# A change to a kernel

A Trainium2 kernel in raw Bass. Each change is traced through the code before it is run; then its result is given, and at the end why.

## The inputs

From the reference program:

~~~python
kernel_name = 'mk_seq_postln_d4_jaxref_r8_ce08e7'
~~~

The reference program's inputs, by name, type and shape:

~~~text
L0_attn_x: float32 [4, 1024, 128]
L0_attn_W_in: float32 [128, 128]
L0_attn_W_router: float32 [4, 128]
L0_attn_W_kv: float32 [256, 128]
L0_attn_W_beta: float32 [128, 128]
L0_attn_b_beta: float32 [4, 32]
L0_attn_W_q: float32 [32, 128]
L0_attn_W_out: float32 [128, 32]
L0_ffn_cn_w1: float32 [128, 128]
L0_ffn_cn_b1: float32 [128]
L0_ffn_cn_w2: float32 [128, 64]
L0_ffn_cn_b2: float32 [64]
L0_ffn_cn_w3: float32 [64, 32]
L0_ffn_cn_b3: float32 [32]
L0_ffn_cn_w4: float32 [32, 1]
L0_ffn_cn_b4: float32 [1]
L0_ffn_gc_w1: float32 [128, 64]
L0_ffn_gc_b1: float32 [64]
L0_ffn_gc_w2: float32 [64, 32]
L0_ffn_gc_b2: float32 [32]
L0_ffn_gc_w3: float32 [32, 1]
L0_ffn_gc_b3: float32 [1]
L0_ffn_adaptive_range: float32 [1]
L1_attn_pre_norm_w: float32 [128]
L1_attn_conv_w: float32 [128, 1, 4]
L1_attn_conv_b: float32 [128]
L1_attn_w_a: float32 [128, 128]
L1_attn_w_i: float32 [128, 128]
L1_attn_w_v: float32 [128, 128]
L1_attn_out_proj_w: float32 [128, 128]
L1_attn_decay_bias: float32 [128]
L1_attn_ffn_norm_w: float32 [128]
L1_attn_w_gate_up: float32 [1024, 128]
L1_attn_w_down: float32 [128, 512]
L1_ffn_weights: float32 [128, 128]
L1_ffn_scale: float32 [128]
L1_ffn_bias: float32 [128]
L2_attn_W_in: float32 [128, 136]
L2_attn_b_in: float32 [136]
L2_attn_W_g: float32 [136, 8]
L2_attn_b_g: float32 [8]
L2_attn_W_out: float32 [136, 128]
L2_attn_b_out: float32 [128]
L2_ffn_w_gate: float32 [352, 128]
L2_ffn_w_up: float32 [352, 128]
L2_ffn_w_down: float32 [128, 352]
L3_attn_ln1_w: float32 [2, 128]
L3_attn_ln2_w: float32 [2, 128]
L3_attn_x_maa: float32 [2, 128]
L3_attn_w_maa: float32 [2, 128]
L3_attn_k_maa: float32 [2, 128]
L3_attn_v_maa: float32 [2, 128]
L3_attn_r_maa: float32 [2, 128]
L3_attn_g_maa: float32 [2, 128]
L3_attn_tm_w1: float32 [2, 128, 160]
L3_attn_tm_w2: float32 [2, 5, 32, 128]
L3_attn_td_w1: float32 [2, 128, 64]
L3_attn_td_w2: float32 [2, 64, 128]
L3_attn_time_decay: float32 [2, 2, 64]
L3_attn_time_first: float32 [2, 2, 64]
L3_attn_Wr: float32 [2, 128, 128]
L3_attn_Wk: float32 [2, 128, 128]
L3_attn_Wv: float32 [2, 128, 128]
L3_attn_Wo: float32 [2, 128, 128]
L3_attn_Wg: float32 [2, 128, 128]
L3_attn_gn_w: float32 [2, 128]
L3_attn_gn_b: float32 [2, 128]
L3_attn_ck_maa: float32 [2, 128]
L3_attn_cr_maa: float32 [2, 128]
L3_attn_cWk: float32 [2, 128, 384]
L3_attn_cWv: float32 [2, 384, 128]
L3_attn_cWr: float32 [2, 128, 128]
L3_attn_ln_out_w: float32 [128]
L3_ffn_Wqkv: float32 [6, 128, 3072]
L3_ffn_q_scale: float32 [6, 64]
L3_ffn_k_scale: float32 [6, 64]
L3_ffn_Wo: float32 [6, 1024, 128]
L3_ffn_ln_g: float32 [6, 128]
L3_ffn_ln_b: float32 [6, 128]
L3_ffn_W1: float32 [6, 128, 682]
L3_ffn_b1: float32 [6, 682]
L3_ffn_W2: float32 [6, 341, 128]
L3_ffn_b2: float32 [6, 128]
~~~

## The kernel

This version passes the check below. Parts that the changes do not touch are left out, as marked.

~~~python
from contextlib import ExitStack
import numpy as np
import concourse.bass as bass
import concourse.mybir as mybir
F32 = mybir.dt.float32
U32 = mybir.dt.uint32
ALU = mybir.AluOpType
ACT = mybir.ActivationFunctionType
AX = mybir.AxisListType.X
P = 128
BATCH, SEQ = 4, 1024
TOK = BATCH * SEQ
# ... lines 13 to 22 left out
class Engine:
    def __init__(self, name, eng, sems, known, found):
        self.name, self.eng, self.sems, self.known, self.found = name, eng, sems, known, found
        self.layer, self.n, self.loops = None, 0, {}
    def enter(self, layer, bias=0):
        self.layer, self.n = layer, bias
# ... lines 29 to 41 left out
    def loaded(self, label=None):
        self.n += 15
        return self.did(label)[0], 16
    def last(self):
        return self._value(self.layer, self.name, tuple(self.loops), self.n, 0, None)
    def after(self, *label, back=0, of=None, layer=None):
        key = (layer or self.layer, *label)
        if self.known is None:
            return self.sems[layer or self.layer, self.name], 1
        return self._value(*self.known.at[key], back, of)
    def _value(self, layer, name, loops, n, back, of):
# ... lines 53 to 55 left out
        if back:
            of = of or loops[-1]
            n -= back * self.known.per[layer, name, of][0]
# ... lines 59 to 94 left out
STEPS = 32
# ... lines 96 to 102 left out
LAYERS = ["cells", "coupling", "recurrence", "binary", "scan", "fp4", "rwkv", "entry", "local", "exit"]
# ... lines 104 to 182 left out
class Core:
    def __init__(self, nc, ctx, ins, out, places, known, found, layers):
# ... lines 185 to 187 left out
        self.sems.update({(a, e): ctx.enter_context(nc.semaphore(f"{a}_{e}_landed"))
                          for a in ("entry", "local", "exit") for e in STREAMS})
# ... lines 190 to 198 left out
        self.dram = ins
# ... lines 200 to 213 left out
    def w(self, layer, name, a=0, n=None):
# ... lines 215 to 217 left out
    def fill(self, e, ring, implied=False):
# ... lines 219 to 224 left out
        elif ring.per_turn is not None:
            e.eng.wait_ge(*e.after("drained", ring.name, ring.phase, k - n + ring.per_turn, back=1))
# ... lines 227 to 238 left out
    def norm_pe(self, e, tag, src, sq, ready, centre=True, mean="mean"):
        if centre:
            for t in range(TILES):
                e.eng.wait_ge(*e.after(*ready, t))
                self.product(e, self.to_dve, [(self.c(mean), src[:, tok(t)])])
# ... lines 244 to 246 left out
    def norm_act(self, e, tag, src, sq, ready, eps, centre=True):
        for t in range(TILES):
# ... lines 249 to 252 left out
            self.nc.scalar.activation(sq[:, tok(t)], src[:, tok(t)], ACT.Square).then_inc(*e.did((tag, "squares", t)))
# ... lines 254 to 262 left out
    def norm_dve(self, e, tag, src, sq, dst, ready, scale=None, centre=True):
        if centre:
            for t in range(TILES):
                e.eng.wait_ge(*e.after(*ready, t))
                bank, label = self.drain(e, self.to_dve)
                self.nc.vector.tensor_tensor(src[:, tok(t)], src[:, tok(t)], bank, ALU.subtract).then_inc(
                    *e.did(label))
                e.found.at[(e.layer, tag, "centred", t)] = e.found.at[(e.layer, *label)]
        for t in range(TILES):
            e.eng.wait_ge(*e.after(tag, "rstd", t))
            if scale is None:
                self.nc.vector.tensor_tensor(dst[:, tok(t)], src[:, tok(t)], sq[:, tok(t)], ALU.mult).then_inc(
                    *e.did((tag, "x", t)))
            else:
                self.nc.vector.scalar_tensor_tensor(dst[:, tok(t)], src[:, tok(t)], scale, sq[:, tok(t)],
# ... lines 278 to 280 left out
    def begin(self, e, layer, bias=0):
        before = "setup" if layer == self.layers[0] else self.layers[self.layers.index(layer) - 1]
# ... lines 283 to 294 left out
    st = core.b[7]
# ... lines 296 to 308 left out
def cells_tensor(core, e):
# ... lines 310 to 357 left out
    with e.turns("time", SEQ // STEPS):
        for s in range(STEPS):
            at = lambda x, h: x[:, h * HALF:(h + 1) * HALF]
            pe.wait_ge(*(e.after("kS", s - 1) if s else e.after("kS", STEPS - 1, back=1)))
# ... lines 362 to 364 left out
            for h in range(PARTS):
                pe.wait_ge(*(e.after("kT", s - 1, h) if s else e.after("kT", STEPS - 1, h, back=1)))
# ... lines 367 to 369 left out
            if s > 0:
                pe.wait_ge(*e.after("S", s - 1, PARTS - 1))
                if s == 1:
                    pe.wait_ge(*e.after("qd_c"))
                    pe.wait_ge(*e.after("out", back=1))
                nc.tensor.matmul(out_bank[:, (s - 1) * 4:s * 4], u["S"][s % 2], u["qd_c"][:, (s - 1) * 4:s * 4],
                                 start=True, stop=True, skip_group_check=True).then_inc(*e.did(("Sq", s - 1)))
            if s + 1 < STEPS:
                if s >= 1:
                    pe.wait_ge(*e.after("outer", s - 1, PARTS - 1))
                else:
                    pe.wait_ge(*e.after("outer", STEPS - 1, PARTS - 1, back=1))
                if (s + 1) % 4 == 0:
                    pe.wait_ge(*e.after("xrep", (s + 1) // 4, back=1))
                values(s + 1, ("v", s + 1))
            g, m = (s // 4 - 1) % G, s % 4
            if m == 0:
                pe.wait_ge(*e.after("xrep", g, back=int(s < 4)))
                pe.wait_ge(*e.after("beta", (g - 2) % G, back=int(s < 8)))
# ... lines 389 to 411 left out
def cells_scalar(core, e):
# ... lines 413 to 430 left out
    def repeat_x(g, start, label, turn=None):
        src = u["xp"][:, start:start + TOK].rearrange("p (b t) -> p t b", b=BATCH)
        src = src[:, 0:4, :] if turn is None else src[:, bass.ds(turn * STEPS, 4), :]
        nc.scalar.activation(u["xrep"][:, 4 * g:4 * g + 4, :].rearrange("p s (b j) -> p s b j", b=BATCH),
                             src.unsqueeze(3).broadcast_to([P, 4, BATCH, 32]), ACT.Copy).then_inc(*e.did(label))
# ... lines 436 to 442 left out
    with e.turns("time", SEQ // STEPS) as turn:
        for s in range(STEPS):
# ... lines 445 to 453 left out
            if s % 4 == 0:
                g = (s // 4 - 2) % G
                act.wait_ge(*e.after("bS", 4 * g + 3, back=int(s < 8)))
                act.wait_ge(*e.after("logits", g, back=int(s < 4)))
# ... lines 458 to 467 left out
def cells_vector(core, e):
# ... lines 469 to 494 left out
    for h in range(2):
        bank, label = core.drain(e, core.to_dve)
        qd = u["qd"][:, 0:TOK].rearrange("p (t b) -> p t b", b=BATCH)[:, h * TILE:(h + 1) * TILE, :]
        tt(qd, bank.unsqueeze(2).broadcast_to([P, TILE, BATCH]),
           core.c("own_seq").unsqueeze(1).broadcast_to([P, TILE, BATCH]), ALU.mult).then_inc(*e.did(label))
# ... lines 500 to 522 left out
    tt(lg, lg, row[0].unsqueeze(1).broadcast_to([P, BLK, SEQ]), ALU.subtract).then_inc(*e.did("lmax"))
# ... lines 524 to 539 left out
    tt(wt, wt, row[0].unsqueeze(1).broadcast_to([P, BLK, SEQ]), ALU.mult).then_inc(*e.did())
# ... lines 541 to 548 left out
    tt(wt, wt, row[1].unsqueeze(1).broadcast_to([P, BLK, SEQ]), ALU.mult).then_inc(*e.did())
# ... lines 550 to 557 left out
    def spread(v, s, h):
        return v[:, NB * h:NB * h + NB, s].unsqueeze(2).broadcast_to([P, NB, NST])
    cut = lambda a, h: a[:, h * HALF:(h + 1) * HALF].rearrange("p (n i) -> p n i", n=NB)
    with e.turns("time", SEQ // STEPS) as turn:
# ... lines 562 to 565 left out
        dve.wait_ge(*e.after("aS", STEPS - 1, back=1))
# ... lines 567 to 571 left out
        dve.wait_ge(*e.after("Sq", STEPS - 1, back=1))
        nc.vector.tensor_scalar(u["qd_c"], u["qd"][:, bass.ds(turn * (STEPS * BATCH), STEPS * BATCH)], 1.0, None,
                                ALU.mult).then_inc(*e.did("qd_c"))
        for s in range(STEPS):
# ... lines 576 to 588 left out
            for h in range(PARTS):
# ... lines 590 to 592 left out
                elif s == 0:
                    dve.wait_ge(*e.after("Sq", STEPS - 2, back=1))
# ... lines 595 to 630 left out
def cells_pool(core, e):
# ... lines 632 to 636 left out
    with e.turns("time", SEQ // STEPS) as turn:
        for s in range(STEPS):
            S = u["S"][s % 2]
            for h in range(PARTS):
                pool.wait_ge(*(e.after("S", s - 1, h) if s else e.after("S", STEPS - 1, h, back=1)))
            if s % 4 == 0:
                pool.wait_ge(*e.after("beta", s // 4, back=int(s // 4 < G - 2)))
            nc.gpsimd.tensor_tensor(u["bS"], S, u["beta"][:, s, :], ALU.mult).then_inc(*e.did(("bS", s)))
            by = lambda v: v[:, :, s].unsqueeze(2).broadcast_to([P, BLK, NST])
# ... lines 646 to 699 left out
def coupling_vector(core, e):
# ... lines 701 to 714 left out
    for c in range(CYCLES):
        src = b[5] if c else core.x
        for t in range(TILES):
# ... lines 718 to 724 left out
            nc.vector.tensor_tensor(b[5][:, tok(t)], b[4][:, tok(t)], src[:, tok(t)], ALU.add).then_inc(
# ... lines 726 to 793 left out
def recurrence_vector(core, e):
# ... lines 795 to 843 left out
    for s in range(BATCH):
# ... lines 845 to 864 left out
        tt(chunks(b[0], s), chunks(b[0], s), sm[:, 64:64 + n].unsqueeze(2).broadcast_to([P, n, CHUNK]),
# ... lines 866 to 978 left out
def round_fp4(core, e, tag, mag, sign, out, other, n, weights_of_sign=True):
# ... lines 980 to 983 left out
    scale, inverse = sm[:, 0:k], sm[:, 1024:1024 + k]
    blocks = lambda a: a.rearrange("p (k i) -> p k i", i=QBLK)
    spread = lambda a: a.unsqueeze(2).broadcast_to([P, k, QBLK])
# ... lines 987 to 991 left out
    nc.vector.reciprocal(inverse, scale).then_inc(*e.did())
    chain()
    tt(blocks(mag), blocks(mag), spread(inverse), ALU.mult).then_inc(*e.did())
# ... lines 995 to 1159 left out
RL, HS, WC = 2, 64, 16
# ... lines 1161 to 1179 left out
def rwkv_tensor(core, e):
# ... lines 1181 to 1184 left out
    for r in range(RL):
# ... lines 1186 to 1202 left out
        for d in range(WC):
            for t in range(TILES):
                pe.wait_ge(*e.after(f"{r}pair", d, t))
                n = (TILE // WC) * (WC - d)
                src = b[7][:, tok(t)] if d == 0 else b[7][:, tok(t)].rearrange("p (c s) -> p c s", s=WC)[:, :, d:WC]
                core.product(e, core.to_dve, [(core.c("block64"), src)], cols=n)
# ... lines 1209 to 1250 left out
def rwkv_scalar(core, e):
# ... lines 1252 to 1256 left out
    for r in range(RL):
# ... lines 1258 to 1295 left out
        for s in range(BATCH):
            for j in range(8):
# ... lines 1298 to 1301 left out
                nc.scalar.activation(m, bank[:, P:2 * P].unsqueeze(1).broadcast_to([P, PER_TILE, P]),
# ... lines 1303 to 1306 left out
                for half in range(2):
                    bank, label = core.drain(e, core.to_act)
                    src = bank.rearrange("p (c v) -> p c v", v=P)
                    dst = b[6 + s % 2][:, (j * 8 + half * 4) * HS:(j * 8 + half * 4 + 4) * HS].rearrange(
                        "p (c v) -> p c v", v=HS)
                    nc.scalar.activation(dst[0:64], src[0:64, :, 0:64], ACT.Copy).then_inc(*e.did())
                    nc.scalar.activation(dst[64:P], src[64:P, :, 64:P], ACT.Copy).then_inc(*e.did(label))
# ... lines 1314 to 1327 left out
def rwkv_vector(core, e):
# ... lines 1329 to 1345 left out
    for r in range(RL):
# ... lines 1347 to 1411 left out
        for s in range(BATCH):
            cs = C[:, seq(s)].rearrange("p (c s) -> p c s", s=WC)
            tt(T[:, seq(s)].rearrange("p (c s) -> p c s", s=WC), cs,
               cs[:, :, WC - 1:WC].broadcast_to([P, CH_SEQ, WC]), ALU.subtract).then_inc(*e.did((f"{r}toend", s)))
            alias((f"{r}pair_done", s), (f"{r}toend", s))
        nc.vector.tensor_copy(core.small2[:, 0:RCH].unsqueeze(2), ends).then_inc(*e.did(f"{r}ends"))
# ... lines 1418 to 1423 left out
        def masked(s, j):
            m = sm[:, (j % 2) * 1024:(j % 2 + 1) * 1024].rearrange("p (c v) -> p c v", c=PER_TILE)
            dve.wait_ge(*e.after(f"{r}vcopy", s, j))
            tt(m, m, core.c("own_chunk").unsqueeze(2).broadcast_to([P, PER_TILE, P]), ALU.mult).then_inc(
# ... lines 1428 to 1505 left out
DEPTH, HEADS, HEAD, WIN = 6, 16, 64, 32
GROUPS = HEADS // 4
SUBS = TILE // P
HALVES = SEQ // TILE
QUARTERS, QTOK = 4, SEQ // 4
# ... lines 1511 to 1515 left out
STREAMS = ("moved", "xs", "xs2", "wk", "wq", "vo", "ffn", "keys_out", "keys_in", "queries_out", "queries_in",
# ... lines 1517 to 1535 left out
def local_layout(i):
    out = {"qk": [], "vo": [], "ffn": [], "scale": []}
    n = HEADS * HEAD
    for d in range(DEPTH):
        g = lambda k: i["L3_ffn_" + k][d]
        qkv = g("Wqkv")
        units = lambda a: a.reshape(P, GROUPS, 4, 2, 32).transpose(0, 1, 3, 2, 4).reshape(P, -1)
# ... lines 1543 to 1556 left out
class Work:
# ... lines 1558 to 1562 left out
    def fill(self, e, *name):
# ... lines 1564 to 1566 left out
        if e.known is not None:
# ... lines 1568 to 1570 left out
            elif e.loops:
                again = max(m for m in range(len(order)) if m % n == k % n)
                e.eng.wait_ge(*e.after("freed", *order[again], back=1))
        return self.banks[k % n]
def local_buffers(core):
    b = core.b
    cut = lambda a, at, n: a[:, at:at + n]
    units = lambda a, n: a.rearrange("p (g u t) -> p g u t", u=2, t=n)
    even = core.wbuf[0]
    return dict(
        Z=b[8], Q=[units(cut(b[1], n * 2048, 2048), QTOK) for n in range(2)],
        K=[units(cut(a, 0, 2304), WIN + QTOK) for a in (b[2], b[0])],
        norms=cut(b[3], 0, 2048).rearrange("p (n g t) -> p n g t", n=2, t=QTOK),
        vo=cut(b[3], 2048, 2048).rearrange("p (r c) -> p r c", r=4),
        table=[cut(b[4], n * SEQ, SEQ) for n in range(4)],
        prob=[cut(b[5], n * 1024, 1024).rearrange("p (c k) -> p c k", c=HEADS) for n in range(2)],
        probT=[cut(b[5], (2 + n) * 1024, 1024).rearrange("p (c w q) -> p c w q", c=HEADS, w=2) for n in range(2)],
        slots=[cut(b[6], n * TILE, TILE) for n in range(8)] + [cut(b[7], n * TILE, TILE) for n in range(4)],
        wk=cut(b[7], 2048, 1024), wq=cut(b[7], 3072, 1024),
        m=[cut(a, 2304, 1024) for a in (b[2], b[0])] + [cut(core.small, n * 1024, 1024) for n in range(2)],
        sq=[cut(a, 3328, TILE) for a in (b[2], b[0])] + [cut(even, 3584 + n * TILE, TILE) for n in range(2)],
        xs=cut(core.x, 0, SEQ), xs2=cut(core.x, SEQ, SEQ),
        fsq=[cut(core.x, 2 * SEQ + n * TILE, TILE) for n in range(2)],
        normed=[cut(core.x, 3 * SEQ + n * TILE, TILE) for n in range(2)],
        gelu=[cut(even, n * TILE, TILE) for n in range(3)], gated=[cut(even, 1536 + n * TILE, TILE) for n in range(3)],
        inverse=[cut(even, 3072 + n * QTOK, QTOK) for n in range(2)], attention=cut(b[2], 3840, QTOK),
        top=[cut(core.heads, 32 * n, 16) for n in range(2)], total=[cut(core.heads, 32 * n + 16, 16) for n in range(2)],
        scales=cut(core.heads, 64, 42), scale=cut(core.heads, 106, 6),
        pairs=[cut(b[6], n * 2048, 2048) for n in range(2)], folded=[cut(b[1], 2048, 2048), cut(b[5], 0, 2048)],
        score_banks=core.bank[3:5], value_banks=core.bank[5:7], out_bank=core.bank[7],
    )
NAMES = ("K", "Q")
def earlier(f):
    return (f - 1, {}) if f else (QUARTERS - 1, {"back": 1})
def ffn_w(core, name, a=0, n=None):
    at, m, rows = core.w_at["ffn"][name]
    return core.wbuf[1][0:rows, at + a:at + (m if n is None else a + n)]
def shifted_load(sp, dst, Z, start, n, first):
    skip = 1 if first else 0
    top = sp.dma_start(dst[0:64, :], Z[0:64, bass.ds(start, n)])
    low = sp.dma_start(dst[64:P, skip:n], Z[64:P, bass.ds(start - 1 + skip, n - skip)])
    return top, low
def entry_sync(core, e):
    sp, u, d_ = e.eng, local_buffers(core), core.dram
    for sem, n in e.everything(core.layers[core.layers.index("entry") - 1] if core.layers[0] != "entry" else "setup"):
        sp.wait_ge(sem, n)
    e.enter("entry")
    st = core.streams(e)
    for s in st.values():
        s.enter("entry")
    sp.dma_start(u["Z"][:, :], core.x[:, :]).then_inc(*st["moved"].loaded())
    sp.dma_start(d_["kept"], core.x[:, :]).then_inc(*st["moved"].loaded("moved"))
    sp.dma_start(core.heads[:, 64:106], d_["scale"]).then_inc(*e.loaded("weights"))
    sp.dma_start(core.b[4][:, :], d_["tables"]).then_inc(*st["ffn"].loaded("tables"))
    sp.dma_start(u["wk"], d_["qk"][0:P, 0:1024]).then_inc(*st["wk"].loaded("wk"))
    sp.dma_start(u["wq"], d_["qk"][0:P, 1024:2048]).then_inc(*st["wq"].loaded("wq"))
    for d in range(2):
        sp.dma_start(u["pairs"][d], d_["pairs"][d * P:d * P + P, :]).then_inc(*st[f"pair{d}"].loaded(("pair", d)))
    sp.wait_ge(*st["moved"].after("moved"))
    for q in range(2):
        top, low = shifted_load(sp, u["xs"][:, q * QTOK:(q + 1) * QTOK], u["Z"], q * QTOK, QTOK, q == 0)
        top.then_inc(*st["xs"].loaded())
        low.then_inc(*st["xs"].loaded("xs" if q else None))
    for name, n in (("K", 0), ("Q", 1)):
        norms_out_in(core, st, sp, e, name, 3)
    for d in range(DEPTH):
        sp.wait_ge(*e.after("folded", d, "scalar"))
        sp.wait_ge(*e.after("folded", d, "vector"))
        sp.dma_start(d_["vo"][d * P:d * P + P, :], u["folded"][d % 2]).then_inc(*st[f"fold{d % 2}"].loaded(("stored", d)))
        if d + 2 < DEPTH:
            sp.dma_start(u["pairs"][d % 2], d_["pairs"][(d + 2) * P:(d + 3) * P, :]).then_inc(
                *st[f"pair{d % 2}"].loaded(("pair", d + 2)))
    sp.wait_ge(*st["fold0"].after("stored", DEPTH - 2))
    sp.wait_ge(*st["fold1"].after("stored", DEPTH - 1))
    sp.dma_start(core.b[3][:, 2048:4096], d_["vo"][0:P, :]).then_inc(*st["vo"].loaded("vo"))
    for s in st.values():
        s.leave()
    e.leave()
def hold(core, e, sem, value):
    e.eng.wait_ge(sem, value)
    if e.loops:
        e.eng.sem_inc(core.sems["setup", "sync_steps"], 1)
def norms_out_in(core, st, sp, e, name, f):
    u, n = local_buffers(core), NAMES.index(name)
    kind = ("keys", "queries")[n]
# ... lines 1656 to 1671 stand in the diff
        sp.wait_ge(sem, n)
    e.enter("local", bias=4096)
    e.eng.sem_inc(*e.did("weights"))
    st = core.streams(e)
    for s in st.values():
        s.enter("local", bias=4096)
    with e.turns("turn", TURNS, also=st.values()) as turn:
        for f in range(QUARTERS):
            slot = (f + 2) % 4
            if f == 2:
                hold(core, e, *e.after("ffn_added", 1, back=1))
            hold(core, e, *e.after("value", slot, 1, 3, **({"back": 1} if f < 2 else {})))
            start = ((turn if f < 2 else turn + 1) % BATCH) * SEQ + slot * QTOK
            top, low = shifted_load(sp, u["xs"][:, slot * QTOK:(slot + 1) * QTOK], u["Z"], start, QTOK, slot == 0)
            top.then_inc(*st["xs"].loaded())
            low.then_inc(*st["xs"].loaded(("xs", f)))
            norms_out_in(core, st, sp, e, "K", f)
            row = bass.ds(((turn + 1) // BATCH) * P, P)
            if f == 2:
                hold(core, e, *e.after("filled", f, "K", 3))
                sp.dma_start(u["wk"], d_["qk"][row, 0:1024]).then_inc(*st["wk"].loaded("wk"))
            norms_out_in(core, st, sp, e, "Q", f)
            if f == 2:
                hold(core, e, *e.after("filled", f, "Q", 3))
                sp.dma_start(u["wq"], d_["qk"][row, 1024:2048]).then_inc(*st["wq"].loaded("wq"))
            if f == 0:
                hold(core, e, *e.after("added", 0))
                hold(core, e, *e.after("ffn_added", 1, back=1))
                top, low = shifted_load(sp, u["xs2"], u["Z"], ((turn + 3) % BATCH) * SEQ, SEQ, True)
                top.then_inc(*st["xs2"].loaded())
                low.then_inc(*st["xs2"].loaded("xs2"))
                width = core.wsize["ffn"]
                sp.dma_start(core.wbuf[1][:, 0:width], d_["ffn"][bass.ds(((turn + 3) // BATCH) * P, P), :]).then_inc(
                    *st["ffn"].loaded("ffn"))
            if f == 3:
                hold(core, e, *e.after("value", 3, 1, 3))
                vrow = bass.ds((((turn + 1) % TURNS) // BATCH) * P, P)
                sp.dma_start(core.b[3][:, 2048:4096], d_["vo"][vrow, :]).then_inc(*st["vo"].loaded("vo"))
    for s in st.values():
        s.leave()
    e.leave()
def exit_sync(core, e):
    sp, u, d_ = e.eng, local_buffers(core), core.dram
    for sem, n in e.everything("local"):
        sp.wait_ge(sem, n)
    e.enter("exit")
    st = core.streams(e)
    for s in st.values():
        s.enter("exit")
    sp.dma_start(core.wbuf[1][:, 0:core.wsize["ffn"]], d_["ffn"][DEPTH * P:(DEPTH + 1) * P, :]).then_inc(
        *e.loaded("weights"))
    sp.dma_start(core.b[4][:, :], d_["kept"]).then_inc(*st["moved"].loaded("kept"))
    sp.wait_ge(*e.after("added", 0))
    top, low = shifted_load(sp, u["xs2"], u["Z"], (BATCH - 1) * SEQ, SEQ, True)
    top.then_inc(*st["xs2"].loaded())
    low.then_inc(*st["xs2"].loaded("xs2"))
    for s in st.values():
        s.leave()
    e.leave()
class LocalTensor:
    def __init__(self, core, e):
        self.core, self.e, self.nc, self.pe, self.u = core, e, core.nc, e.eng, local_buffers(core)
        core.work.filled = 0
    def project(self, f, name, g):
        e, pe, u, a = self.e, self.pe, self.u, (f + 1) % QUARTERS
        if g == 0 and e.layer == "local":
            if name == "K":
                pf, kw = earlier(f)
                pe.wait_ge(*e.after("xs", pf, **kw))
            if f == 3:
                pe.wait_ge(*e.after("w" + name.lower()))
        elif g == 0:
            pe.wait_ge(*e.after("xs"))
            pe.wait_ge(*e.after("cleared"))
            pe.wait_ge(*e.after("w" + name.lower()))
        bank = self.core.work.fill(e, f, name, g)
        for n in range(2):
            mm = self.nc.tensor.matmul(bank[:, n * QTOK:(n + 1) * QTOK], u["w" + name.lower()][:, (2 * g + n) * P:(2 * g + n + 1) * P],
                                       u["xs"][:, a * QTOK:(a + 1) * QTOK], start=True, stop=True)
        mm.then_inc(*e.did(("filled", f, name, g)))
    def sums(self, f, name):
        e, pe, u = self.e, self.pe, self.u
        bank = self.core.work.fill(e, f, name, "sums")
        pe.wait_ge(*e.after("squares", f, name, GROUPS - 1))
        for n in range(2):
            for g in range(GROUPS):
                mm = self.nc.tensor.matmul(bank[32 * g:32 * g + 32, 0:QTOK], self.core.c("spread"),
                                           u["sq"][g][:, n * QTOK:(n + 1) * QTOK], start=n == 0, stop=n == 1,
                                           skip_group_check=True)
        mm.then_inc(*e.did(("filled", f, name, "sums")))
    def score_masks(self, f, jj):
        e, pe, u, nc, core = self.e, self.pe, self.u, self.nc, self.core
        pf, kw = earlier(f)
        if jj == 0:
            pe.wait_ge(*e.after("scaled", pf, "Q", GROUPS - 1, **kw))
        pe.wait_ge(*(e.after("lowered", f, 0) if jj else e.after("lowered", pf, 1, **kw)))
        n = SUBS * 2 * WIN
        lo = P + (n if f == 0 and jj == 0 else 0)
        for bank in u["score_banks"]:
            nc.tensor.matmul(bank.rearrange("p (g k) -> p g k", g=2), core.half[:, 0:P],
                             core.half[:, lo:lo + n].unsqueeze(1).broadcast_to([P, 2, n]), start=True, stop=False,
# ... lines 1773 to 1790 left out
    def value(self, f, jj, win):
        e, pe, u = self.e, self.pe, self.u
        if f == 0 and jj == 0 and win == 0:
            pe.wait_ge(*e.after("vo", back=1))
# ... lines 1795 to 1799 left out
        else:
            pf, kw = earlier(f)
            pe.wait_ge(*e.after("kept", pf, 1, win + 2, **kw))
        bank = u["value_banks"][win % 2]
        for c in range(4):
            mm = self.nc.tensor.matmul(bank[32 * c:32 * c + 32, :], u["xs"][:, at:at + WIN], u["vo"][:, c],
                                       start=True, stop=True)
        mm.then_inc(*e.did(("value", f, jj, win)))
    def attend(self, q, jj):
        e, pe, u = self.e, self.pe, self.u
        if e.layer == "local":
            kw = {"back": 1} if jj and q == QUARTERS - 1 else {}
            pe.wait_ge(*e.after("turned", q, jj, **kw))
            pe.wait_ge(*e.after("kept", q, jj, 3, **kw))
            if jj == 0:
                pe.wait_ge(*e.after("added", q))
        terms = [(n, g) for n in range(2) for g in range(GROUPS)]
# ... lines 1817 to 1826 left out
    def turn_back(self, f):
# ... lines 1828 to 1832 left out
        mm.then_inc(*e.did(("back", f)))
    def mean(self, h):
        e, pe = self.e, self.pe
        bank = self.core.work.fill(e, "mean", h)
        if h == 0:
            pe.wait_ge(*e.after("xs2"))
            if e.layer == "local":
                pe.wait_ge(*e.after("cleared", back=1))
# ... lines 1841 to 1865 left out
def entry_tensor(core, e):
    core.begin(e, "entry")
    t, u = LocalTensor(core, e), local_buffers(core)
    for name in NAMES:
        for g in range(GROUPS):
            t.project(3, name, g)
        t.sums(3, name)
    for d in range(DEPTH):
        e.eng.wait_ge(*e.after("pair", d))
        for c in range(4):
            if d:
                e.eng.wait_ge(*e.after("fold", d - 1, c))
            for g in range(GROUPS):
# ... lines 1879 to 1884 left out
def entry_scalar(core, e):
# ... lines 1886 to 1888 left out
    for name in NAMES:
        for g in range(GROUPS):
            a.square(3, name, g)
        a.inverse(3, name)
# ... lines 1893 to 1901 left out
def entry_vector(core, e):
# ... lines 1903 to 1916 left out
    nc.vector.memset(u["xs"][64:P, 0:1], 0.0).then_inc(*e.did())
# ... lines 1918 to 1920 left out
    for name in NAMES:
        for g in range(GROUPS):
# ... lines 1923 to 1933 left out
def entry_pool(core, e):
    core.begin(e, "entry")
    p = LocalPool(core, e)
    for name in NAMES:
        for g in range(GROUPS):
            p.add(3, name, g)
    p.keep_last(3)
    for name in NAMES:
        for g in range(GROUPS):
            p.scale(3, name, g)
    e.leave()
def local_tensor(core, e):
    core.begin(e, "local", bias=4096)
# ... lines 1947 to 1992 left out
class LocalScalar:
    def __init__(self, core, e):
        self.core, self.e, self.nc, self.act, self.u = core, e, core.nc, e.eng, local_buffers(core)
    def square(self, f, name, g):
# ... lines 1997 to 2000 left out
        elif e.layer == "local":
            pf, kw = earlier(f)
            act.wait_ge(*e.after("filled", pf, "Q", "sums", **kw))
        self.nc.scalar.activation(u["sq"][g], self.core.work.place(e, f, name, g), ACT.Square).then_inc(
            *e.did(("squares", f, name, g)))
    def inverse(self, f, name):
        e, act, n = self.e, self.act, NAMES.index(name)
        r = self.u["inverse"][n]
# ... lines 2009 to 2011 left out
        self.nc.scalar.activation(r, r, ACT.Exp, scale=-0.5).then_inc(*e.did(("inverse", f, name)))
# ... lines 2013 to 2027 left out
    def attention(self, f):
        e, act, u = self.e, self.act, self.u
        act.wait_ge(*e.after("attended", (f - 1) % QUARTERS, 1))
        if e.layer == "local":
            pf, kw = earlier(f)
            act.wait_ge(*e.after("back", pf, **kw))
# ... lines 2034 to 2044 left out
                                  bias=self.core.c("eps5")).then_inc(*e.did(("freed", "variance", h)))
        act.wait_ge(*e.last())
        self.nc.scalar.activation(self.u["fsq"][h], self.u["fsq"][h], ACT.Exp, scale=-0.5).then_inc(
            *e.did(("frstd", h)))
    def gelus(self, h, ks):
        e, act = self.e, self.act
        self.nc.scalar.preload_act_table(ACT.Gelu)
        for k in ks:
            n = IC[k][1]
            act.wait_ge(*e.after("filled", "gate", h, k))
            if e.layer == "local" and h == 0:
                act.wait_ge(*e.after("gated", 1, k, back=1))
            elif h:
                act.wait_ge(*e.after("gated", 0, k))
            self.nc.scalar.activation(self.u["gelu"][k][0:n], self.core.work.place(e, "gate", h, k)[0:n], ACT.Gelu,
                                      bias=ffn_w(self.core, "b1gate", k, 1)[0:n]).then_inc(*e.did(("freed", "gate", h, k)))
        self.nc.scalar.preload_act_table_set(LN_EXP)
def local_scalar(core, e):
    core.begin(e, "local", bias=4096)
    a = LocalScalar(core, e)
    core.nc.scalar.preload_act_table_set(LN_EXP)
    with e.turns("turn", TURNS):
        for f in range(QUARTERS):
            for g in range(GROUPS):
                a.square(f, "K", g)
            a.keep_value(f, 0, 0)
            a.keep_value(f, 0, 1)
            a.square(f, "Q", 0)
            a.attention(f)
            a.inverse(f, "K")
            if f == 1:
                a.ffn_squares(0)
                a.ffn_squares(1)
            for g in range(1, GROUPS):
                a.square(f, "Q", g)
            a.keep_value(f, 0, 2)
            a.keep_value(f, 0, 3)
            a.inverse(f, "Q")
            if f == 1:
                a.ffn_inverse(0)
                a.ffn_inverse(1)
            if f == 3:
                for win in range(4):
                    a.keep_value(f, 1, win)
            a.exps(f, 0)
            if f >= 2:
                a.gelus(f - 2, range(1))
            if f < 3:
                for win in range(4):
                    a.keep_value(f, 1, win)
            if f >= 2:
                a.gelus(f - 2, range(1, 3))
            a.exps(f, 1)
    e.leave()
class LocalVector:
    def __init__(self, core, e):
        self.core, self.e, self.nc, self.dve, self.u = core, e, core.nc, e.eng, local_buffers(core)
    def chain(self):
        self.dve.wait_ge(*self.e.last())
    def rope(self, f, name, g):
        e, dve, u, n = self.e, self.dve, self.u, NAMES.index(name)
        p, a, bank = 4 * n + g, (f + 1) % QUARTERS, self.core.work.place(e, f, name, g)
        m, stt = u["m"][p % 4], self.nc.vector.scalar_tensor_tensor
        dve.wait_ge(*e.after("squares", f, name, g))
        if name == "Q":
            dve.wait_ge(*e.after("turned_pair", f, "K", g))
        elif e.layer == "local":
            pf, kw = earlier(f)
            dve.wait_ge(*e.after("turned_pair", pf, "Q", g, **kw))
        at = slice(a * QTOK, (a + 1) * QTOK)
        cos, sin = u["table"][2 - 2 * n][:, at], u["table"][3 - 2 * n][:, at]
        s = u["scale"][:, 3 - 3 * n:6 - 3 * n]
        x = [bank[:, 0:QTOK], bank[:, QTOK:2 * QTOK]]
        part = lambda k: m[:, k * QTOK:(k + 1) * QTOK]
        stt(part(0), x[0], s[:, 0:1], cos, ALU.mult, ALU.mult).then_inc(*e.did())
        stt(part(1), x[1], s[:, 1:2], cos, ALU.mult, ALU.mult).then_inc(*e.did())
        stt(part(2), x[1], s[:, 2:3], sin, ALU.mult, ALU.mult).then_inc(*e.did())
        stt(part(3), x[0], s[:, 0:1], sin, ALU.mult, ALU.mult).then_inc(*e.did(("freed", f, name, g)))
    def guard(self, f, name):
        e, dve, n = self.e, self.dve, NAMES.index(name)
# ... lines 2125 to 2131 stand in the diff
    def lower(self, f, jj):
        e, dve, u = self.e, self.dve, self.u
        top, prob = u["top"][jj], u["prob"][jj]
        dve.wait_ge(*e.after("scored", f, jj))
        banks = [bank.rearrange("p (h k) -> p h k", h=8) for bank in u["score_banks"]]
        for b, bank in enumerate(banks):
            self.nc.vector.tensor_reduce(top[:, 8 * b:8 * b + 8], bank, AX, ALU.max).then_inc(*e.did())
        self.chain()
        for b, bank in enumerate(banks):
            self.nc.vector.tensor_tensor(prob[:, 8 * b:8 * b + 8, :], bank,
                                         top[:, 8 * b:8 * b + 8].unsqueeze(2).broadcast_to([P, 8, 2 * WIN]),
                                         ALU.subtract).then_inc(*e.did())
        e.name_last("lowered", f, jj)
    def normalise(self, f, jj):
        e, dve, u = self.e, self.dve, self.u
        p, total = u["prob"][jj], u["total"][jj]
        dve.wait_ge(*e.after("exp", f, jj))
        self.nc.vector.tensor_reduce(total, p, AX, ALU.add).then_inc(*e.did())
        self.chain()
        self.nc.vector.reciprocal(total, total).then_inc(*e.did())
        self.chain()
        self.nc.vector.tensor_tensor(p, p, total.unsqueeze(2).broadcast_to([P, HEADS, 2 * WIN]), ALU.mult).then_inc(
            *e.did())
        self.chain()
        if jj:
            dve.wait_ge(*e.after("attended", (f - 1) % QUARTERS, 1))
        else:
            pf, kw = earlier(f)
            dve.wait_ge(*e.after("attended", pf, 0, **kw))
        self.nc.vector.transpose(u["probT"][jj].rearrange("p c w q -> p (c w q)").bitcast(U32),
                                 p.rearrange("p c k -> p (c k)").bitcast(U32)).then_inc(*e.did(("turned", f, jj)))
    def add(self, f, start):
        e, dve, u = self.e, self.dve, self.u
        dve.wait_ge(*e.after("back", f))
        dve.wait_ge(*e.last())
        y = u["Z"][:, bass.ds(start, QTOK)]
        self.nc.vector.tensor_tensor(y, y, u["out_bank"][:, 2 * P:4 * P], ALU.add).then_inc(*e.did(("added", f)))
    def centre(self, h):
        e, dve = self.e, self.dve
        xf = self.u["xs2"][:, tok(h)]
        dve.wait_ge(*e.after("filled", "mean", h))
        self.nc.vector.tensor_tensor(xf, xf, self.core.work.place(e, "mean", h), ALU.subtract).then_inc(
            *e.did(("freed", "mean", h)))
        e.name_last("centred", h)
    def norm(self, h):
        e, dve, n = self.e, self.dve, self.u["normed"][h]
        dve.wait_ge(*e.after("frstd", h))
        if e.layer == "local":
            dve.wait_ge(*e.after("ffn"))
            dve.wait_ge(*e.after("filled", "a", h, 2, back=1))
        self.nc.vector.scalar_tensor_tensor(n, self.u["xs2"][:, tok(h)], ffn_w(self.core, "ln_g"), self.u["fsq"][h], ALU.mult,
                                            ALU.mult).then_inc(*e.did())
        self.chain()
        self.nc.vector.tensor_scalar(n, n, ffn_w(self.core, "ln_b"), None, ALU.add).then_inc(*e.did(("normed", h)))
        if h:
            self.nc.vector.memset(self.u["xs2"][64:P, 0:1], 0.0).then_inc(*e.did("cleared"))
    def gate(self, h, k):
        e, dve, n = self.e, self.dve, IC[k][1]
        dve.wait_ge(*e.after("freed", "gate", h, k))
        dve.wait_ge(*e.after("filled", "a", h, k))
        if h:
            dve.wait_ge(*e.after("filled", "down", 0))
        elif e.layer == "local":
            dve.wait_ge(*e.after("filled", "down", 1, back=1))
        self.nc.vector.scalar_tensor_tensor(self.u["gated"][k][0:n], self.core.work.place(e, "a", h, k)[0:n],
                                            ffn_w(self.core, "b1a", k, 1)[0:n], self.u["gelu"][k][0:n], ALU.add,
                                            ALU.mult).then_inc(*e.did(("freed", "a", h, k)))
        e.name_last("gated", h, k)
    def ffn_add(self, h, start):
        e, dve = self.e, self.dve
        dve.wait_ge(*e.after("filled", "down", h))
        dve.wait_ge(*e.last())
        y = self.u["Z"][:, bass.ds(start + h * TILE, TILE)]
        self.nc.vector.scalar_tensor_tensor(y, self.core.work.place(e, "down", h), ffn_w(self.core, "b2"), y, ALU.add,
                                            ALU.add).then_inc(*e.did(("freed", "down", h)))
        e.name_last("ffn_added", h)
def local_vector(core, e):
    core.begin(e, "local", bias=4096)
    v = LocalVector(core, e)
    with e.turns("turn", TURNS) as turn:
        old = ((turn + 3) % BATCH) * SEQ
        for f in range(QUARTERS):
# ... lines 2214 to 2218 left out
            for name in NAMES:
                for g in range(GROUPS):
# ... lines 2221 to 2223 left out
            v.add(f, (turn % BATCH) * SEQ + (f - 1) * QTOK if f else old + 3 * QTOK)
# ... lines 2225 to 2242 left out
class LocalPool:
    def __init__(self, core, e):
        self.core, self.e, self.nc, self.pool, self.u = core, e, core.nc, e.eng, local_buffers(core)
# ... lines 2246 to 2248 left out
    def add(self, f, name, g):
# ... lines 2250 to 2252 left out
        if g == 0 and e.layer == "local":
            pf, kw = earlier(f)
            pool.wait_ge(*e.after("scored", pf, 1, **kw))
        dst = self.tokens(f, name)[:, g]
        cos, sin = (m[:, k * 2 * QTOK:(k + 1) * 2 * QTOK].rearrange("p (u t) -> p u t", u=2) for k in range(2))
        self.nc.gpsimd.tensor_tensor(dst, cos, sin, ALU.add).then_inc(
            *e.did(("turned_pair", f, name, g)))
    def scale(self, f, name, g):
        e, pool, u, n = self.e, self.pool, self.u, NAMES.index(name)
        if g == 0:
            pool.wait_ge(*e.after(("keys", "queries")[n] + "_in", f))
            pool.wait_ge(*e.last())
        x = self.tokens(f, name)[:, g]
        self.nc.gpsimd.tensor_tensor(x, x, u["norms"][:, n, g].unsqueeze(1).broadcast_to([P, 2, QTOK]), ALU.mult).then_inc(
            *e.did(("scaled", f, name, g)))
    def keep_last(self, f):
# ... lines 2269 to 2273 left out
        if e.layer == "local":
            pool.wait_ge(*e.after("scored", f, 0))
        norms = u["norms"][:, 0, :, QTOK - WIN:].unsqueeze(2).broadcast_to([P, GROUPS, 2, WIN])
        self.nc.gpsimd.tensor_tensor(u["K"][(a + 1) % 2][:, :, :, 0:WIN], u["K"][a % 2][:, :, :, QTOK:], norms,
                                     ALU.mult).then_inc(*e.did(("before", f)))
def local_pool(core, e):
    core.begin(e, "local", bias=4096)
    p = LocalPool(core, e)
    with e.turns("turn", TURNS):
        for f in range(QUARTERS):
            for name in NAMES:
                for g in range(GROUPS):
                    p.add(f, name, g)
            p.keep_last(f)
            for name in NAMES:
                for g in range(GROUPS):
# ... lines 2290 to 2322 left out
def exit_vector(core, e):
# ... lines 2324 to 2326 left out
    v.add(0, start + 3 * QTOK)
# ... lines 2328 to 2344 left out
PROGRAMS = {
# ... lines 2346 to 2353 left out
    "local": (local_tensor, local_scalar, local_vector, local_pool),
    "exit": (exit_tensor, exit_scalar, exit_vector, idle_pool("exit")),
}
SYNC = {"entry": entry_sync, "local": local_sync, "exit": exit_sync}
def program(nc, x, const, dram, weights, out, places, known, found, layers):
    with ExitStack() as ctx:
        core = Core(nc, ctx, dram, out, places, known, found, layers)
# ... lines 2361 to 2371 left out
        def _(sp):
            e = engine("sync", sp)
            e.enter("setup")
            sp.dma_start(core.x[:], x).then_inc(*e.loaded())
            sp.dma_start(core.const[:], const).then_inc(*e.loaded("weights"))
            e.leave()
            for k, layer in enumerate(layers):
# ... lines 2379 to 2386 left out
                sp.dma_start(core.wbuf[LAYERS.index(layer) % 2][:, 0:n], weights[layer]).then_inc(
                    *e.loaded("weights"))
# ... lines 2389 to 2415 left out
def run_layers(inputs, layers, bacc, launch):
    i = {k: np.asarray(v) for k, v in inputs.items()}
    layers = [a for k in layers for a in (("entry", "local", "exit") if k == "local" and "entry" not in layers else (k,))]
    w = layouts(i)
    local = local_layout(i)
    stacked = lambda name: np.concatenate([pack(d) for d in local[name]])
    arrays = {"x": np.ascontiguousarray(i["L0_attn_x"].reshape(TOK, P).T),
              "const": pack(constants()), "tables": pack(local_shapes()[0]),
              "qk": stacked("qk"), "pairs": stacked("vo"), "ffn": stacked("ffn"),
              "scale": np.concatenate([pack(d) for d in local["scale"]], axis=1),
              **{"w_" + k: pack(w[k]) for k in layers if k not in SYNC}}
    places = {k: columns(v) for k, v in w.items()}
    places["ffn"] = columns(local["ffn"][0])
    def make():
        nc = bacc.Bacc("TRN2", target_bir_lowering=False, num_devices=1)
        ap = {n: nc.dram_tensor(n, a.shape, F32, kind="ExternalInput").ap() for n, a in arrays.items()}
        for n, shape in (("kept", (P, TOK)), ("vo", (DEPTH * P, 4 * TILE)), ("norms", (32, QTOK))):
            ap[n] = nc.dram_tensor(n, shape, F32, kind="Internal").ap()
        out = nc.dram_tensor("out", (P, TOK), F32, kind="ExternalOutput").ap()
# ... lines 2435 to 2438 left out
~~~

## The check

Each version is built for the chip and then run in the instruction-level simulator with its race detector on. The run must end, and the outputs must be finite and agree with the reference within bounds. A version can fail by a data race, a semaphore race, a deadlock, NaN or inf, wrong values, a read of memory that it has not written, or a refusal by the build. The simulator fills memory that was never written with NaN and refuses most reads of bytes that still belong to an earlier tile.

## Change 1, to the kernel above

~~~diff
--- before.py
+++ after.py
@@ -1656,16 +1656,11 @@
     pf, kw = earlier(f)
     hold(core, e, *e.after("inverse", f, name))
     if e.layer == "local":
-        hold(core, e, *e.after(kind + "_in", pf, **kw))
-    scratch = core.dram["norms"][16 * n:16 * n + 16, :]
-    sp.dma_start(scratch, u["inverse"][n][0:P:8, :]).then_inc(*st[kind + "_out"].loaded((kind + "_out", f)))
-    hold(core, e, *st[kind + "_out"].after(kind + "_out", f))
-    if e.layer == "local":
         hold(core, e, *e.after("scaled", pf, name, GROUPS - 1, **kw))
-    for r in range(4):
-        src = scratch.rearrange("(g r) t -> r g t", r=4)[r].unsqueeze(0).broadcast_to([32, GROUPS, QTOK])
-        sp.dma_start(u["norms"][32 * r:32 * r + 32, n], src).then_inc(
-            *st[kind + "_in"].loaded((kind + "_in", f) if r == 3 else None))
+    for g in range(GROUPS):
+        src = u["inverse"][n][32 * g:32 * g + 32, :].unsqueeze(1).broadcast_to([32, 4, QTOK])
+        sp.dma_start(u["norms"][:, n, g].rearrange("(p m) t -> p m t", m=4), src).then_inc(
+            *st[kind + "_in"].loaded((kind + "_in", f) if g == 3 else None))
 def local_sync(core, e):
     sp, u, d_ = e.eng, local_buffers(core), core.dram
     for sem, n in e.everything("entry"):
@@ -2125,7 +2120,7 @@
         dve.wait_ge(*e.after("filled", f, name, "sums"))
         if e.layer == "local":
             pf, kw = earlier(f)
-            dve.wait_ge(*e.after(("keys", "queries")[n] + "_out", pf, **kw))
+            dve.wait_ge(*e.after(("keys", "queries")[n] + "_in", pf, **kw))
         self.nc.vector.tensor_scalar(self.u["inverse"][n], self.core.work.place(e, f, name, "sums")[:, 0:QTOK], 1e-24, None,
                                      ALU.max).then_inc(*e.did(("freed", f, name, "sums")))
         e.name_last("guarded", f, name)
~~~

### Trace

1. The diff, in order.
- `norms_out_in`, local only: the hold on `kind + "_in"` of the earlier quarter goes. The hold on `"scaled", pf, name, GROUPS - 1` stays and now comes first.
- The DMA to DRAM `norms` scratch, its `_out` increments and the hold on `_out` go.
- The loads go from four over `r` (32 partitions by four groups, from DRAM) to four over `g`: SBUF `inverse[n]`, 32 partitions, each row repeated four times, into `norms[:, n, g]`. The name `_in` sits on the fourth.
- `guard`: the wait before DVE overwrites `inverse[n]` moves from `_out` to `_in` of the earlier quarter.

2. Shapes. GROUPS = 16 // 4 = 4 and QTOK = 1024 // 4 = 256. `inverse[n]` is cut from `wbuf[0]` at columns 3072 + 256n, 128 by 256. `norms` is b[3] columns 0 to 2047, viewed as `p (n g t)`, so `norms[:, n, g]` is 128 by 256 at column 1024n + 256g. The destination splits into 32 by 4 by 256. The source `[32, 256]` becomes 32 by 1 by 256, then 32 by 4 by 256. Counts agree, and the four loads cover all groups of one name. For n = 1, g = 3 the columns are 1792 to 2047, clear of `vo`, which begins at 2048.

3. Does each partition get the right value? The old path took rows 0:P:8, so scratch row 4g + r held inverse row 32g + 8r, which went to partitions 32r to 32r + 31 of group g. The new path puts inverse row 32g + p at partitions 4p to 4p + 3. For g = 0, partition 0 gets row 0 in both. Partition 31 gets row 7 now and row 0 before. Partition 32 gets row 8 in both. Partition 127 with g = 3 gets row 127 now and row 120 before. These agree if rows 8r to 8r + 7 of a group are equal.

4. Are those rows equal? `sums` writes `bank[32 * g:32 * g + 32, 0:QTOK]` with `core.c("spread")` as stationary operand, 32 columns for four heads. The constant's contents are left out. Taking every eighth row is what a constant with each head repeated eight times would call for, and its name fits that. All 128 rows are written by the eight matmuls, and `guard` and `inverse` treat the whole width, so the newly read rows are initialised. The equality itself is not printed.

5. Is the destination pattern legal? Seen as a flat pattern it is partition step 4 count 32, then partition step 1 count 4, then 256 elements. The Trainium skill (DMA: Bandwidth & Descriptors) says that an SBUF-side DMA pattern whose non-leading dim steps whole partitions builds and runs, yet on silicon applies the later step inside the partition's row. There, m = 1 would land past the row of b[3] and partitions 4p + 1 to 4p + 3 would miss their values. In flat indexing, by contrast, it is the mapping of step 3. The check is a build and a simulator run, and no printed line says which reading the simulator takes. This is one place where values could break. The source has dim 0 over partitions and a zero step in dim 1, and a source may repeat.

6. Does the first new DMA see finished `inverse` data? `hold(core, e, *e.after("inverse", f, name))` waits on the Exp activation, which carries `e.did(("inverse", f, name))`. That is ACT's final write to r, and the DMA is issued after it. Ordered.

7. Can `guard` overwrite `inverse[n]` while the DMAs still read it? The reads are now in the `_in` loads. `guard` for f waits `_in` of pf, whose label is on the fourth load and whose value counts all four at 16 each, 64 per quarter. The full sum needs every one of the four to finish. With f = 0 the earlier quarter is 3 with `back=1`, and for f = 2 it is 1 in the same turn. The moved wait covers the moved reader.

8. Can the new loads overwrite `norms` while Pool reads it? The sync engine holds on `scaled` of pf, group 3. `scale` reads `norms[:, n, g]` for g = 0 to 3 in order on one queue, and ScalarE/VectorE/GpSimdE queues are strict FIFO. Each core serves its own partitions and the increment on the last instruction needs all eight cores, so it follows each core's earlier reads. `keep_last(f)` reads the K norms before the K `scale` calls on that queue, so `scaled` K covers it too.

9. Does dropping the `_in` hold open a write-after-write, or mix two quarters on one semaphore? `scale` at g = 0 waits `(keys|queries)_in` of that quarter, and `scaled` comes after. So `scaled` of pf implies all 64 increments of pf landed before the first of f. The DVE reader of `_in` pf has also passed before it: the loads hold on `inverse` f, which follows `guard` f, which made that wait. The four loads write disjoint columns. Closed on both counts.

10. Do the removed `_out` increments leave a waiter? The printed waiters were the hold and `guard`, and both are gone. In entry, `"keys_out"` and `"queries_out"` streams now count zero. `entry_sync` and `local_sync` enter all streams, and ones such as `pair0` and `moved` have no load in local, so a stream without loads is already carried through the turn loop. `hold` runs less often, with fewer increments of `sync_steps`. Its consumer, if any, is left out.

11. Is there a cycle? For K in f = 0: guard waits the last turn's `_in` 3, ACT waits guard, SP waits inverse, Pool waits `_in`. In entry no wait on an earlier quarter exists. Every edge points back to an older quarter or to an earlier step of the same quarter, and SP no longer waits for the scratch store, so its order only loosens.

12. Weighing. Ordering holds throughout, by the moved `guard` wait and the kept `scaled` hold. The riskiest access is the split-partition destination of step 5, unsafe on silicon by the skill. Under flat indexing its values close by step 3, given repeated rows in `spread`. The forecast is a narrow pass in the simulator, with wrong values the leading alternative.

Verdict before the run: it passes the check (chance of passing: 54 in 100).

### Result

The version was refused by the build.

~~~text
AssertionError: Cannot rearrange SBTensorHandle or PSumTensorHandle across different partitions
  line 2366, in program: @block.sync
  line 2378, in _: SYNC[layer](core, e)
  line 1635, in entry_sync: norms_out_in(core, st, sp, e, name, 3)
  line 1662, in norms_out_in: sp.dma_start(u["norms"][:, n, g].rearrange("(p m) t -> p m t", m=4), src).then_inc(
~~~

## Trying a fix

Step 5 named the split-partition destination. The refusal is at line 1662, reached from entry_sync at line 1635: `rearrange("(p m) t -> p m t", m=4)` splits the 128 partitions of `norms[:, n, g]` into 32 by 4. Giving each `m` its own DMA, with the partitions stepping by 4 in dim 0 alone, avoids that split.

~~~diff
--- before.py
+++ after.py
@@ -1659,7 +1659,7 @@
         hold(core, e, *e.after("scaled", pf, name, GROUPS - 1, **kw))
     for g in range(GROUPS):
-        src = u["inverse"][n][32 * g:32 * g + 32, :].unsqueeze(1).broadcast_to([32, 4, QTOK])
-        sp.dma_start(u["norms"][:, n, g].rearrange("(p m) t -> p m t", m=4), src).then_inc(
-            *st[kind + "_in"].loaded((kind + "_in", f) if g == 3 else None))
+        for m in range(4):
+            sp.dma_start(u["norms"][m:P:4, n, g], u["inverse"][n][32 * g:32 * g + 32, :]).then_inc(
+                *st[kind + "_in"].loaded((kind + "_in", f) if g == 3 and m == 3 else None))
 def local_sync(core, e):
     sp, u, d_ = e.eng, local_buffers(core), core.dram
~~~

Slice `m:P:4` gives 32 partitions by 256 on both sides and keeps the map from row 32g + p to partitions 4p to 4p + 3. Sixteen loads per name raise the count from 64 to 256 per quarter and 1024 per turn, below the bias of 4096. The last label counts all sixteen, so both waits still cover every load. Risks are the unprinted repetition in `spread` and the left-out loop bookkeeping; a pass is more likely than not. Chance of passing: 72 in 100.

The patched version failed with a semaphore race.

~~~text
SemaphoreRace: SP (I-393) increments semaphore 171:local_xs_landed from 4160 to 4176 and is not ordered after PE (I-7933)'s wait for it >= 4160, which can be met by SP (I-321) (incremented it to 4144), SP (I-328) (incremented it to 4160) and also by SP (I-328) (incremented it to 4160) and this update: on hardware the wait may pass after either.
~~~

### A second try, on top of the first

The run shows that the first fault is gone: the build accepts the strided slices, and a second fault that the refusal hid now shows. With bias 4096 and 32 per quarter on `local_xs_landed`, f = 1 ends at 4160, which `project` at f = 2 awaits, and the first load of f = 2 adds 4176. Its holds, `ffn_added` of the last turn and `value` 0, 1, 3, order it neither after that wait nor after the increments up to 4160. The deleted hold on `kind + "_out"` likely did: it awaited a DMA issued later from SP, whose strongly ordered increments follow earlier ones of the same engines. A repair has to await the landing of `("xs", f)` before the next quarter's loads. A hold beside the K norms does so without the scratch store. The other streams' printed next loads follow holds that cover their waiters.

~~~diff
--- before.py
+++ after.py
@@ -1682,4 +1682,5 @@
             low.then_inc(*st["xs"].loaded(("xs", f)))
             norms_out_in(core, st, sp, e, "K", f)
+            hold(core, e, *st["xs"].after("xs", f))
             row = bass.ds(((turn + 1) // BATCH) * P, P)
             if f == 2:
~~~

Each `xs` increment now follows the full landing of the quarter before, the last quarter of a turn included, so PE's wait can count no later one. SP waits only for its own issued loads, so no cycle arises. One more step per quarter replaces some of the removed holds. What remains is the repetition in `spread` and another ordering that the removed `_out` holds gave, perhaps at the turn's end; a pass is likely. Chance of passing: 77 in 100.

The patched version passed the check.

The run confirms both repairs together: the strided slices build, and with the `xs` hold no race is reported; the patched version was not run on a chip. The patch cures the fault. With it the sync engine waits for the quarter's `xs` loads before it goes on to the Q norms. Awaiting that landing is not the only repair, as the second try has it: a hold that orders the next quarter's first load after PE's wait would meet the rule too. That the deleted `_out` hold had given this order was put as likely, since parts are left out. The contents of `spread` are left out too; that its rows repeat as the new loads need is borne out only by outputs that agree within the bounds.

## Why change 1 failed

The builder's own assertion decides the first fault: an `SBTensorHandle` or `PSumTensorHandle` cannot be rearranged across different partitions. Before the change, rows were split only on the DRAM `scratch`.

For a wait for at least a count of DMA increments, as here, an increment that the wait did not count must be ordered after the wait or after the increments that it counted. The `_out` hold most likely gave the second of these in each quarter, since the awaited store was issued after that quarter's `xs` loads.

On a chip. The build refuses this version, so no program exists and nothing reaches a chip.

The trace in hindsight. Step 5 found the exact expression and the skill rule against it, then asked only which reading "the simulator takes". It said "no printed line says" and assumed that the expression would build at all; step 12 turned that into "a narrow pass". Wrong values were ranked next, and a build refusal was never weighed. Step 2's "Counts agree" checked sizes and not whether axis 0 may be split.

The printed code pointed to the answer. Its on-chip rearrangements keep `p` whole, as in `"p (n g t) -> p n g t"` and `"p (c s) -> p c s"`. The old load split rows only on DRAM, in `scratch.rearrange("(g r) t -> r g t", r=4)`, and the old store to `scratch` took spaced partitions by a slice, `[0:P:8, :]`. The skill page says that such a pattern "Builds and runs", and here the builder's own assertion disagrees, so that sentence was weak ground for expecting a program.

The orderings closed in steps 6 to 9 agree with the printed waits, and do not bear on either fault. Step 12's "Ordering holds throughout" is false: those steps did not check the `xs` stream, where the race was reported once the program could be built. Step 10 looked for waiters left behind by `_out`, and step 11 noted only that the order "loosens". The trace never asked what else the deleted hold had ordered, such as the `xs` loads of two quarters that share one semaphore. The first try left that open, and its run reported the race; the patched version holds on those loads explicitly and passes.

To carry over. When a change replaces a DRAM-side row rearrangement by one on an SBUF tensor, check whether it splits the partition axis. A split such as `"(p m) t -> p m t"` is refused here, while a strided slice in dim 0, one DMA for each offset, is accepted. When a change deletes a DMA's completion hold, check also which earlier DMAs from the same engine that hold had kept in order.
